# A change to a kernel

A Trainium2 kernel in Tile. Each change is traced through the code before it is run; then its result is given, and at the end why.

## The inputs

From the reference program:

~~~python
kernel_name = 'mk_sandwich_d1_jaxref_r8_2bfc5d'
~~~

The reference program's inputs, by name, type and shape:

~~~text
L0_attn_x: float32 [8, 512, 128]
L0_attn_wq: float32 [1, 128, 128]
L0_attn_wk: float32 [1, 128, 128]
L0_attn_wv: float32 [1, 128, 128]
L0_attn_wo: float32 [1, 128, 128]
L0_ffn_g1: float32 [128]
L0_ffn_g2: float32 [128]
L0_ffn_w_down: float32 [128, 64]
L0_ffn_wq: float32 [64, 64]
L0_ffn_wk: float32 [64, 64]
L0_ffn_wv: float32 [64, 64]
L0_ffn_w_up: float32 [64, 128]
L0_ffn_router_w: float32 [128, 8]
L0_ffn_w1: float32 [8, 128, 256]
L0_ffn_w2: float32 [8, 256, 128]
L0_ffn_w3: float32 [8, 128, 256]
~~~

## The kernel

This version passes the check below.

~~~python
from contextlib import ExitStack
import concourse.bass as bass
import concourse.tile as tile
from concourse import mybir
from concourse.masks import make_identity
from concourse._compat import with_exitstack
F32 = mybir.dt.float32
BF16 = mybir.dt.bfloat16
I32 = mybir.dt.int32
AF = mybir.ActivationFunctionType
ALU = mybir.AluOpType
AX = mybir.AxisListType
P = 128
EPS = 1e-5
NEG_BF = -(2.0**100)
@with_exitstack
def kernel_body(
    ctx: ExitStack,
    tc: tile.TileContext,
    x: bass.AP,
    a_wq: bass.AP,
    a_wk: bass.AP,
    a_wv: bass.AP,
    a_wo: bass.AP,
    g1: bass.AP,
    g2: bass.AP,
    w_down: bass.AP,
    f_wq: bass.AP,
    f_wk: bass.AP,
    f_wv: bass.AP,
    w_up: bass.AP,
    router_w: bass.AP,
    w1: bass.AP,
    w2: bass.AP,
    w3: bass.AP,
    rope_a: bass.AP,
    rope_f: bass.AP,
    out: bass.AP,
):
    nc = tc.nc
    B, T, D = x.shape
    NT = T // P
    L = w_down.shape[1]
    H, HD, HP = 16, 4, 32
    NG = H // 4
    HR, S9 = P // 2, 9 * HD
    SM = HR - 3
    E, _, F = w1.shape
    FC = F // P
    GB = B // 2
    GT = GB * NT
    const = ctx.enter_context(tc.tile_pool(name="const", bufs=1))
    keep = ctx.enter_context(tc.tile_pool(name="keep", bufs=1))
    work = ctx.enter_context(tc.tile_pool(name="work", bufs=2))
    deep = ctx.enter_context(tc.tile_pool(name="deep", bufs=4))
    stat = ctx.enter_context(tc.tile_pool(name="stat", bufs=2))
    dram = ctx.enter_context(tc.tile_pool(name="dram", bufs=1, space=bass.MemoryType.DRAM))
    psum = {}
    def banks(stack, **bufs):
        for name, n in bufs.items():
            psum[name] = stack.enter_context(
                tc.tile_pool(name=f"ps_{name}_{n}", bufs=n, space=bass.MemoryType.PSUM)
            )
    def wide(name):
        return psum["wide"].tile([P, 2, 512], F32, tag="wide", name=name)
    def bank(name):
        return psum["bank"].tile([P, 512], F32, tag="bank", name=name)
    x_all = keep.tile([P, B * NT, D], F32, name="x_all")
    for b in range(B):
        nc.sync.dma_start(
            out=x_all[:, b * NT : (b + 1) * NT, :],
            in_=x[b].rearrange("(t p) d -> p t d", p=P),
        )
        if b == 0:
            ropea = const.tile([P, 2, T], F32, name="ropea")
            nc.sync.dma_start(out=ropea, in_=rope_a)
    wqk = const.tile([P, 2, 2, D], F32, name="wqk")
    for i, w in enumerate((a_wq, a_wk)):
        nc.scalar.dma_start(out=wqk[:, i, 0, :], in_=w[0])
        nc.scalar.dma_start(out=wqk[:, i, 1, 0 : D // 2], in_=w[0][:, D // 2 : D])
        nc.scalar.dma_start(out=wqk[:, i, 1, D // 2 : D], in_=w[0][:, 0 : D // 2])
    wv = const.tile([P, D], F32, name="wv")
    nc.scalar.dma_start(out=wv, in_=a_wv[0])
    wo = const.tile([P, D], F32, name="wo")
    nc.scalar.dma_start(out=wo, in_=a_wo[0])
    w1s = const.tile([P, E, F], F32, name="w1s")
    w3s = const.tile([P, E, F], F32, name="w3s")
    w2s = const.tile([P, E, FC, D], F32, name="w2s")
    for s in range(2):
        es = slice(s * E // 2, (s + 1) * E // 2)
        nc.sync.dma_start(out=w1s[:, es, :], in_=w1[es].rearrange("e d f -> d e f"))
        nc.sync.dma_start(out=w3s[:, es, :], in_=w3[es].rearrange("e d f -> d e f"))
        nc.sync.dma_start(
            out=w2s[:, es, :, :], in_=w2[es].rearrange("e (c f) d -> f e c d", f=P)
        )
    ident = const.tile([P, P], F32, name="ident")
    make_identity(nc, ident)
    half = const.tile([P, 2 * GT], F32, name="half")
    nc.gpsimd.memset(half, -0.5)
    q_rows, k_rows = [], []
    for i in range(2):
        q_rows.append(keep.tile([P, H // 2, T], BF16, name=f"q_rows{i}"))
        rows = keep.tile([P, H // 2, T], BF16, name=f"k_rows{i}")
        k_rows.append(rows)
    vpads = []
    for i in range(NG):
        pad = keep.tile([P, NT, 4, HP], F32, name=f"vpad{i}")
        vpads.append(pad)
    def fill():
        for i, pad in enumerate(vpads):
            nc.gpsimd.memset(pad, 0.0)
            nc.gpsimd.memset(pad[:, :, :, i * 2 * HD + HD : i * 2 * HD + HD + 1], 1.0)
            yield
        fixed = const.tile([P // 2, 1, T], BF16, name="fixed")
        nc.gpsimd.memset(fixed[: P // 4], 1.0)
        nc.gpsimd.memset(fixed[P // 4 :], 0.0)
        for rows in k_rows:
            for h in range(2):
                at = h * HR + SM
                nc.sync.dma_start(
                    out=rows[at : at + 3], in_=fixed[:3].to_broadcast([3, H // 2, T])
                )
        for rows in q_rows + k_rows:
            for h in range(2):
                at = h * HR + S9
                nc.sync.dma_start(
                    out=rows[at : at + SM - S9],
                    in_=fixed[P // 4 : P // 4 + SM - S9].to_broadcast([SM - S9, H // 2, T]),
                )
        yield
    h_all = keep.tile([P, B * NT, D], F32, name="h_all")
    tT_all = keep.tile([P, B, T], F32, name="tT_all")
    gate_all = keep.tile([P, B * NT, E], F32, name="gate_all")
    def root(x, tag):
        n = x.shape[1]
        y = stat.tile([P, n], F32, tag=f"root_{tag}", name=f"root_{tag}")
        nc.gpsimd.tensor_tensor(y, x, half[:, :n], ALU.pow)
        return y
    def moments(src, n0, tag, n=NT):
        st = stat.tile([P, n, 6], F32, tag="bnst", name=f"bnst_{tag}_{n0}")
        mv = stat.tile([P, n, 2], F32, tag=f"mv_{tag}", name=f"mv_{tag}_{n0}")
        for i in range(n):
            nc.vector.bn_stats(st[:, i, :], src[:, n0 + i, :])
        for i in range(n):
            nc.vector.bn_aggr(mv[:, i, :], st[:, i, :])
        return mv
    def ln_stats(src, n0, tag, n=NT):
        mv = moments(src, n0, tag, n)
        ve = stat.tile([P, n], F32, tag="ve", name=f"ve_{tag}_{n0}")
        nc.vector.tensor_scalar(ve, mv[:, :, 1], EPS, None, ALU.add)
        return mv, root(ve, tag)
    def ln_apply(dst, src, st, i):
        mv, rstd = st
        nc.vector.tensor_scalar(
            dst, src, mv[:, i, 0:1], rstd[:, i : i + 1], ALU.subtract, ALU.mult
        )
    def transposed(src, name, rows=P):
        ps = bank(name)
        for t in range(NT):
            nc.tensor.transpose(ps[:rows, t * P : (t + 1) * P], src[:, t, :], ident)
        return ps
    wvo = const.tile([P, D], F32, name="wvo")
    def fuse_projections():
        ps = bank("wvo_ps")
        nc.tensor.transpose(ps[:, :P], wv, ident)
        wvT = work.tile([P, D], F32, tag="sq", name="wvT", bufs=1)
        nc.scalar.copy(wvT, ps[:, :P])
        ps = bank("wvo_ps2")
        nc.tensor.matmul(ps[:, :P], wvT, wo, start=True, stop=True)
        mean = stat.tile([P, 1], F32, tag="wvo_mean", name="wvo_mean", bufs=1)
        nc.vector.tensor_reduce(mean, ps[:, :P], AX.X, ALU.add)
        nc.vector.tensor_scalar(mean, mean, 1.0 / D, None, ALU.mult)
        nc.vector.tensor_scalar(wvo, ps[:, :P], mean, None, ALU.subtract)
    def minus_product(a, b, tag, name):
        d = stat.tile([P, b.shape[1]], F32, tag=tag, name=name)
        nc.gpsimd.tensor_tensor(d, a, b, ALU.mult)
        nc.gpsimd.tensor_scalar(d, d, -1.0, None, ALU.mult)
        return d
    x_stats, h_scale = {}, {}
    def stats_x(b):
        mv, rstd = ln_stats(x_all, b * NT, "x")
        x_stats[b] = minus_product(mv[:, :, 0], rstd, "shift_x", f"shift_x_{b}"), rstd
    class Wide:
        def __init__(self, b):
            self.b = b
            self.tiles = slice(b * NT, (b + 1) * NT)
            self.probs, self.roped = [], []
        def norm(self):
            b = self.b
            shift, rstd = x_stats.pop(b)
            self.xn = work.tile([P, NT, D], F32, tag="xn", name=f"xn_{b}")
            for t in range(NT):
                nc.scalar.activation(
                    self.xn[:, t, :],
                    x_all[:, b * NT + t, :],
                    AF.Identity,
                    bias=shift[:, t : t + 1],
                    scale=rstd[:, t : t + 1],
                )
        def turn(self):
            ps = transposed(self.xn, f"xnT_ps_{self.b}")
            self.xnT = work.tile([P, T], F32, tag="xnT", name=f"xnT_{self.b}")
            nc.scalar.copy(self.xnT, ps)
        def project(self, i):
            b = self.b
            pq = wide(f"pq_{b}_{i}")
            for s in range(2):
                nc.tensor.matmul(pq[:, s, :], wqk[:, i, s, :], self.xnT, start=True, stop=True)
            two = deep.tile([P, 2, T], F32, tag="pk", name=f"two_{b}_{i}", bufs=5)
            nc.vector.tensor_tensor(two, pq, ropea, ALU.mult)
            r = work.tile([P, T], F32, tag=f"roped{i}", name=f"roped_{b}_{i}", bufs=1)
            nc.gpsimd.tensor_tensor(r, two[:, 0, :], two[:, 1, :], ALU.add)
            self.roped.append(r)
        def values(self):
            pv = bank(f"pv_{self.b}")
            for t in range(NT):
                nc.tensor.matmul(
                    pv[:, t * P : (t + 1) * P],
                    self.xnT[:, t * P : (t + 1) * P],
                    wvo,
                    start=True,
                    stop=True,
                )
            self.v = work.tile([P, NT, D], F32, tag="v", name=f"v_{self.b}")
            nc.scalar.copy(self.v, pv.rearrange("p (t d) -> p t d", d=D))
        def scores(self, half):
            b = self.b
            q, k = self.roped
            if half == 0:
                self.sums = work.tile([P, NT], F32, tag="sums", name=f"sums_{b}")
            sc = wide(f"sc_{b}_{half}")
            for i in range(2):
                t = 2 * half + i
                n = (t + 1) * P
                nc.tensor.matmul(sc[:, i, :n], q[:, t * P : n], k[:, :n], start=True, stop=False)
                nc.tensor.matmul(sc[:, i, t * P : n], ident_bf, mask_a, start=False, stop=True)
            for i in range(2):
                t = 2 * half + i
                n = (t + 1) * P
                nmax = deep.tile([P, 1], F32, tag="nmax", name=f"nmax_{b}_{t}")
                nc.vector.tensor_reduce(nmax, sc[:, i, :n], AX.X, ALU.max, negate=True)
                p = deep.tile([P, T], F32, tag="p", name=f"p_{b}_{t}")
                nc.scalar.activation(
                    p[:, :n],
                    sc[:, i, :n],
                    AF.Exp,
                    bias=nmax,
                    accum_out=self.sums[:, t : t + 1],
                )
                self.probs.append(p)
        def turn_probs(self, *tiles):
            b = self.b
            if 0 in tiles:
                self.pT = work.tile([P, 10 * P], F32, tag="pT", name=f"pT_{b}", bufs=1)
            parts = [(t, j) for t in tiles for j in range(t + 1)]
            n, at = len(parts) * P, tiles[0] * (tiles[0] + 1) // 2 * P
            ps = bank(f"pT_ps_{b}_{tiles[0]}")
            for i, (t, j) in enumerate(parts):
                nc.tensor.transpose(
                    ps[:, i * P : (i + 1) * P], self.probs[t][:, j * P : (j + 1) * P], ident
                )
            nc.scalar.copy(self.pT[:, at : at + n], ps[:, :n])
        def weigh(self):
            self.pr = bank(f"pr_{self.b}")
            for t in range(NT):
                for j in range(t + 1):
                    at = (t * (t + 1) // 2 + j) * P
                    nc.tensor.matmul(
                        self.pr[:, t * P : (t + 1) * P],
                        self.pT[:, at : at + P],
                        self.v[:, j, :],
                        start=(j == 0),
                        stop=(j == t),
                    )
            self.rinv = work.tile([P, NT], F32, tag="rinv", name=f"rinv_{self.b}")
            nc.vector.reciprocal(self.rinv, self.sums)
            nc.vector.tensor_tensor(
                h_all[:, self.tiles, :],
                self.pr.rearrange("p (t d) -> p t d", d=D),
                self.rinv.unsqueeze(2).to_broadcast([P, NT, D]),
                ALU.mult,
            )
        def norm_result(self):
            self.r = ln_stats(h_all, self.b * NT, "r")[1]
        def add(self):
            n0 = self.b * NT
            for t in range(NT):
                nc.vector.scalar_tensor_tensor(
                    x_all[:, n0 + t, :],
                    h_all[:, n0 + t, :],
                    self.r[:, t : t + 1],
                    x_all[:, n0 + t, :],
                    ALU.mult,
                    ALU.add,
                )
        def close(self):
            self.norm_result()
            yield
            self.add()
            yield
            self.norm_sum()
            yield
        def norm_sum(self):
            b = self.b
            mv = moments(x_all, b * NT, "h")
            ve = stat.tile([P, 2 * NT], F32, tag="ve2", name=f"ve2_{b}")
            nc.vector.tensor_scalar(ve[:, :NT], mv[:, :, 1], EPS, None, ALU.add)
            nc.vector.tensor_scalar(ve[:, NT:], mv[:, :, 1], 1.0 + EPS, EPS**2, ALU.mult, ALU.add)
            kept = keep.tile([P, 2, 2 * NT], F32, name=f"h_scale_{b}")
            nc.gpsimd.tensor_tensor(kept[:, 0, :], ve, half[:, : 2 * NT], ALU.pow)
            for i in range(2):
                at = slice(i * NT, (i + 1) * NT)
                nc.gpsimd.tensor_tensor(kept[:, 1, at], mv[:, :, 0], kept[:, 0, at], ALU.mult)
            nc.gpsimd.tensor_scalar(kept[:, 1, :], kept[:, 1, :], -1.0, None, ALU.mult)
            h_scale[b] = kept
    batches = [Wide(b) for b in range(B)]
    with tc.manual_schedule():
        stats_x(0)
        batches[0].norm()
        stats_x(1)
    wdown = const.tile([P, L], F32, name="wdown")
    nc.gpsimd.dma_start(out=wdown, in_=w_down)
    wqkv = const.tile([L, 3, L], F32, name="wqkv")
    for i, w in enumerate((f_wq, f_wk, f_wv)):
        nc.gpsimd.dma_start(out=wqkv[:, i, :], in_=w)
    wup = const.tile([L, D], F32, name="wup")
    nc.gpsimd.dma_start(out=wup, in_=w_up)
    wr = const.tile([P, E], F32, name="wr")
    nc.gpsimd.dma_start(out=wr, in_=router_w)
    g1c = const.tile([P, 1], F32, name="g1c")
    nc.gpsimd.dma_start(out=g1c, in_=g1.rearrange("(p o) -> p o", o=1))
    g2c = const.tile([P, 1], F32, name="g2c")
    nc.gpsimd.dma_start(out=g2c, in_=g2.rearrange("(p o) -> p o", o=1))
    ropef = const.tile([P, NT, 2, HD], F32, name="ropef")
    nc.gpsimd.dma_start(out=ropef, in_=rope_f.rearrange("(t p) s d -> p t s d", p=P))
    ident_bf = const.tile([P, P], BF16, name="ident_bf")
    nc.vector.tensor_copy(ident_bf, ident)
    mask_a = const.tile([P, P], BF16, name="mask_a")
    nc.gpsimd.memset(mask_a, 0.0)
    nc.gpsimd.affine_select(
        out=mask_a,
        in_=mask_a,
        compare_op=ALU.is_ge,
        fill=NEG_BF,
        base=0,
        pattern=[[-1, P]],
        channel_multiplier=1,
    )
    def half_masks(name, sign):
        m = const.tile([P, 2, P], BF16, name=name)
        nc.gpsimd.memset(m, 0.0)
        for i in range(2):
            for h in range(2):
                at = m[i * HR : (i + 1) * HR, h, :]
                nc.gpsimd.affine_select(
                    out=at,
                    in_=at,
                    compare_op=ALU.is_ge,
                    fill=NEG_BF,
                    base=sign * HR * h,
                    pattern=[[-sign, P]],
                    channel_multiplier=sign,
                )
        return m
    mask_q = half_masks("mask_q", -1)
    mask_k = half_masks("mask_k", 1)
    order = const.tile([P, E], F32, name="order")
    for e in range(E):
        nc.gpsimd.memset(order[:, e : e + 1], float(E - e))
    def split(thirds, x, r):
        a, b, c = thirds
        nc.gpsimd.tensor_copy(a, x)
        nc.gpsimd.tensor_tensor(r, x, a, ALU.subtract)
        yield
        nc.gpsimd.tensor_copy(b, r)
        nc.gpsimd.tensor_tensor(c, r, b, ALU.subtract)
    made = {}
    def scaled(dst, b, t, i):
        nc.gpsimd.tensor_scalar(
            dst,
            x_all[:, b * NT + t, :],
            h_scale[b][:, 0, i + t : i + t + 1],
            h_scale[b][:, 1, i + t : i + t + 1],
            ALU.mult,
            ALU.add,
        )
    wg = const.tile([P, 3, L], F32, name="wg")
    wqk4 = const.tile([P, 2, 2, HD, H], F32, name="wqk4")
    rope4 = const.tile([P, 2, T], F32, name="rope4")
    def prepare():
        ps = bank("wdT_ps")
        nc.tensor.transpose(ps[:L, :P], wdown, ident)
        wdT = work.tile([L, D], F32, tag="cT", name="wdT", bufs=1)
        nc.scalar.copy(wdT, ps[:L, :P])
        yield
        ps = bank("wg_ps")
        nc.tensor.matmul(
            ps[:, : 3 * L], wdT, wqkv.rearrange("l a n -> l (a n)"), start=True, stop=True
        )
        nc.scalar.activation(
            wg.rearrange("p a n -> p (a n)"), ps[:, : 3 * L], AF.Copy, scale=g1c
        )
        yield
        for s in range(2):
            for i in range(2):
                for d in range(HD):
                    nc.gpsimd.tensor_copy(
                        wqk4[:, s, i, d, :].rearrange("p (g c) -> p c g", g=NG),
                        wg[:, i, :].rearrange("p (c g d) -> p c g d", g=NG, d=HD)[
                            :, :, :, d ^ s
                        ],
                    )
            yield
        wide4 = work.tile([P, NT * 2, P], F32, tag="two4", name="rope_wide", bufs=1)
        for i in range(2):
            nc.vector.tensor_copy(
                wide4[:, :, i * L : (i + 1) * L].rearrange("p n (d h) -> p n d h", h=H),
                ropef.rearrange("p t s d -> p (t s) d").unsqueeze(3).to_broadcast(
                    [P, NT * 2, HD, H]
                ),
            )
            yield
        for s in range(2):
            ps = transposed(wide4[:, s::2, :], f"rope_ps_{s}")
            nc.scalar.copy(rope4[:, s, :], ps)
            yield
    def queue(b):
        return nc.sync if b < 2 else nc.gpsimd
    def ffn_front(b):
        hs = work.tile([P, NT, D], F32, tag="hs", name=f"hs_{b}", bufs=1)
        for t in range(NT):
            scaled(hs[:, t, :], b, t, NT)
            if t % 2:
                yield
        yield
        ps = transposed(hs, f"hT_ps_{b}")
        hT = work.tile([P, T], F32, tag="hT", name=f"hT_{b}", bufs=1)
        nc.scalar.copy(hT, ps)
        yield
        yield
        pqk = wide(f"pqk_{b}")
        for s in range(2):
            nc.tensor.matmul(
                pqk[:, s, :],
                wqk4[:, s].rearrange("p i d h -> p (i d h)"),
                hT,
                start=True,
                stop=True,
            )
        two = work.tile([P, 2, T], F32, tag="two4", name=f"two4_{b}", bufs=1)
        nc.vector.tensor_tensor(two, pqk, rope4, ALU.mult)
        yield
        pv = bank(f"pvs_{b}")
        for t in range(NT):
            nc.tensor.matmul(
                pv[:, t * L : (t + 1) * L],
                hT[:, t * P : (t + 1) * P],
                wg[:, 2, :],
                start=True,
                stop=True,
            )
        vs = work.tile([P, NT, H, HD], F32, tag="vs", name=f"vs_{b}", bufs=3)
        nc.scalar.copy(vs, pv[:, : NT * L].rearrange("p (t h d) -> p t h d", h=H, d=HD))
        rot = work.tile([P, T], F32, tag="hs", name=f"rot_{b}", bufs=1)
        nc.gpsimd.tensor_tensor(rot, two[:, 0, :], two[:, 1, :], ALU.add)
        yield
        thirds = work.tile([P, 3, T], BF16, tag="thirds", name=f"thirds_{b}", bufs=1)
        left = work.tile([P, 2, T], F32, tag="two4", name=f"left_{b}", bufs=1)
        yield from split([thirds[:, i, :] for i in range(3)], rot, left[:, 0, :])
        q_dram = dram.tile([3, 3, HD, H, T], BF16, name=f"q_dram_{b}")
        k_dram = dram.tile([3, 3, HD, H, T], BF16, name=f"k_dram_{b}")
        for r in range(3):
            for dst, src in (
                (q_dram[r], thirds[:L, r : r + 1, :].to_broadcast([L, 3, T])),
                (k_dram[r], thirds[L:]),
            ):
                queue(b).dma_start(out=dst.rearrange("a d h t -> (d h) a t"), in_=src)
            yield
        made[b] = q_dram, k_dram, vs
    def load_rows(b):
        for rows, src in zip((q_rows[b % 2], k_rows[b % 2]), made[b][0:2]):
            halves = src.rearrange("r a d (p i) t -> i (r a d) p t", i=2)
            for i in range(2):
                queue(b).dma_start(out=rows[i * HR : i * HR + S9], in_=halves[i])
    class Unit:
        def __init__(self, n):
            self.b, self.g = divmod(n, NG)
            self.n = n
            self.name = f"{self.b}_{self.g}"
            self.q, self.k = q_rows[self.b % 2], k_rows[self.b % 2]
            self.p = {}
            self.sc = {}
        def values(self):
            nc.gpsimd.tensor_copy(
                vpads[self.g][:, :, :, self.g * 2 * HD : self.g * 2 * HD + HD],
                made[self.b][2][:, :, self.g :: NG, :],
            )
        def mask(self, out, which, i):
            at = slice(i * HR, (i + 1) * HR)
            for h in range(2):
                nc.tensor.matmul(
                    out[:, :, h * HR : (h + 1) * HR],
                    which[at, h, :],
                    ident_bf[at, at].unsqueeze(1).to_broadcast([HR, out.shape[1], HR]),
                    start=False,
                    stop=(h == 1),
                )
        def rowwise(self, parts):
            if parts == ((NT - 1, 0),):
                self.nm = work.tile([P, 2, 2, NT], F32, tag="nm", name=f"nm_{self.name}")
            sc = self.sc[parts] = wide(f"sm_{self.name}_{parts[0][0]}_{parts[0][1]}")
            c, ends = 0, []
            for t, pair in parts:
                n = (t + 1) * P
                for i in range(2):
                    at = slice(i * HR, i * HR + SM)
                    nc.tensor.matmul(
                        sc[:, i, c : c + n],
                        self.q[at, 2 * self.g + pair, t * P : n],
                        self.k[at, 2 * self.g + pair, :n],
                        start=(c == 0),
                        stop=False,
                    )
                c += n
                ends.append(c // P - 1)
            for i in range(2):
                blocks = sc[:, i, :].rearrange("p (c n) -> p c n", n=P)
                self.mask(blocks[:, ends[0] :: max(ends[-1] - ends[0], 1), :], mask_q, i)
        def highest(self, parts):
            sc = self.sc.pop(parts)
            c = 0
            if len({t for t, _ in parts}) == 1:
                parts = ((parts[0][0], tuple(pair for _, pair in parts)),)
            for t, pair in parts:
                pairs = pair if isinstance(pair, tuple) else (pair,)
                n, w = (t + 1) * P, len(pairs)
                nc.vector.tensor_reduce(
                    self.nm[:, :, pairs[0] : pairs[0] + w, t],
                    sc[:, :, c : c + w * n].rearrange("p i (c n) -> p i c n", n=n),
                    AX.X,
                    ALU.max,
                    negate=True,
                )
                c += w * n
        def lower(self):
            self.m3 = work.tile([P, 2, 3, 2, NT], BF16, tag="m3", name=f"m3_{self.name}")
            left = work.tile([P, 2, 2, NT], F32, tag="nmr", name=f"nmr_{self.name}")
            for _ in split([self.m3[:, :, k] for k in range(3)], self.nm, left):
                pass
        def turn_m(self):
            n = 2 * 3 * 2 * NT
            ps = psum["bank"].tile([P, 2, T], BF16, tag="bank", name=f"m3T_{self.name}_ps")
            nc.tensor.transpose(
                ps[:n, 0, :P], self.m3.rearrange("p i k c t -> p (i k c t)"), ident_bf
            )
            m3T = work.tile([n, P], BF16, tag="m3T", name=f"m3T_{self.name}")
            nc.scalar.copy(m3T, ps[:n, 0, :P])
            for i in range(2):
                for k in range(3):
                    at, row = (3 * i + k) * 2 * NT, i * HR + SM + k
                    nc.sync.dma_start(
                        out=self.q[row : row + 1, 2 * self.g : 2 * self.g + 2, :].rearrange(
                            "r p (t c) -> r (p t) c", c=P
                        ),
                        in_=m3T[at : at + 2 * NT, :],
                    )
        def columnwise(self, parts):
            sc = self.sc[parts] = wide(f"sT_{self.name}_{parts[0][0]}_{parts[0][1]}")
            c = 0
            for j, pair in parts:
                n = T - j * P
                for i in range(2):
                    at = slice(i * HR, (i + 1) * HR)
                    nc.tensor.matmul(
                        sc[:, i, c : c + n],
                        self.k[at, 2 * self.g + pair, j * P : (j + 1) * P],
                        self.q[at, 2 * self.g + pair, j * P :],
                        start=(c == 0),
                        stop=False,
                    )
                last = c
                c += n
            for i in range(2):
                blocks = sc[:, i, : last + P].rearrange("p (c n) -> p c n", n=P)
                self.mask(blocks[:, :: max(last // P, 1), :], mask_k, i)
        def weights(self, parts):
            sc = self.sc.pop(parts)
            p = deep.tile(
                [P, 2, T], F32, tag="pk", name=f"pk_{self.name}_{parts[0][0]}_{parts[0][1]}", bufs=5
            )
            c = 0
            for j, pair in parts:
                last, c = c, c + T - j * P
                self.p[j, pair] = p[:, :, last:c]
            nc.scalar.activation(p[:, :, :c], sc[:, :, :c], AF.Exp, scale=HD**-0.5)
        def weigh(self, j):
            if (self.g, j) == (0, 0):
                made[self.b] += (psum["po"].tile([P, T], F32, tag="po", name=f"po_{self.b}"),)
            po = made[self.b][3]
            for h in range(4):
                nc.tensor.matmul(
                    po[h * HP : (h + 1) * HP, j * P :],
                    vpads[self.g][:, j, h, :],
                    self.p[j, h // 2][:, h % 2, :],
                    start=(self.g == 0 and j == 0),
                    stop=(self.g == NG - 1 and j == 2),
                )
    def ffn_back(b):
        po = made.pop(b)[3]
        oT = work.tile([P, T], F32, tag="oT", name=f"foT_{b}", bufs=1)
        nc.scalar.copy(oT, po)
        return back_steps(b, oT)
    def back_steps(b, oT):
        for t in range(NT):
            scaled(h_all[:, b * NT + t, :], b, t, 0)
            if t % 2:
                yield
        pn = bank(f"pn_{b}")
        for t in range(NT):
            nc.tensor.transpose(pn[:, t * P : (t + 1) * P], oT[:, t * P : (t + 1) * P], ident)
        pn8 = pn.rearrange("p (n d) -> p n d", d=2 * HD)
        rinv = work.tile([P, NT * H], F32, tag="frinv", name=f"frinv_{b}")
        nc.vector.reciprocal(rinv, pn8[:, :, HD])
        o_nat = work.tile([P, NT, L], F32, tag="o_nat", name=f"o_nat_{b}", bufs=1)
        nc.vector.tensor_tensor(
            o_nat.rearrange("p t (h d) -> p (t h) d", d=HD),
            pn8[:, :, 0:HD],
            rinv.unsqueeze(2).to_broadcast([P, NT * H, HD]),
            ALU.mult,
        )
        yield
        ps = transposed(o_nat, f"onT_ps_{b}", rows=L)
        onT = work.tile([L, T], F32, tag="cT", name=f"onT_{b}", bufs=1)
        nc.scalar.copy(onT, ps[:L, :])
        yield
        pu = bank(f"pu_{b}")
        for t in range(NT):
            nc.tensor.matmul(
                pu[:, t * P : (t + 1) * P], onT[:, t * P : (t + 1) * P], wup, start=True, stop=True
            )
        n = slice(b * NT, (b + 1) * NT)
        nc.vector.tensor_tensor(
            h_all[:, n, :], h_all[:, n, :], pu.rearrange("p (t d) -> p t d", d=D), ALU.add
        )
        yield
        yield from normed(b)
    logits_all = keep.tile([P, B * NT, E], F32, name="logits_all")
    def normed(b):
        n = slice(b * NT, (b + 1) * NT)
        sq = work.tile([P, NT, D], F32, tag="hs", name=f"sq_{b}", bufs=1)
        nc.gpsimd.tensor_tensor(sq, h_all[:, n, :], h_all[:, n, :], ALU.mult)
        w = D // 2
        while w > 0:
            dst = sq[:, :, :w]
            if w == 1:
                ss = stat.tile([P, NT], F32, tag="ss", name=f"ss_{b}")
                dst = ss.unsqueeze(2)
            nc.gpsimd.tensor_tensor(dst, sq[:, :, :w], sq[:, :, w : 2 * w], ALU.add)
            w //= 2
        nc.gpsimd.tensor_scalar(ss, ss, 1.0 / D, EPS, ALU.mult, ALU.add)
        rs = root(ss, "t")
        yield
        yield
        ts = work.tile([P, NT, D], F32, tag="xn", name=f"ts_{b}")
        for t in range(NT):
            nc.gpsimd.tensor_scalar(
                ts[:, t, :], h_all[:, b * NT + t, :], rs[:, t : t + 1], None, ALU.mult
            )
            if t % 2:
                yield
        yield
        yield
        ps = transposed(ts, f"tT_ps_{b}")
        nc.scalar.activation(tT_all[:, b, :], ps, AF.Copy, scale=g2c)
        yield
        pl = bank(f"pl_{b}")
        for t in range(NT):
            nc.tensor.matmul(
                pl[:, t * E : (t + 1) * E],
                tT_all[:, b, t * P : (t + 1) * P],
                wr,
                start=True,
                stop=True,
            )
        nc.vector.tensor_copy(
            logits_all[:, n, :], pl[:, : NT * E].rearrange("p (t e) -> p t e", e=E)
        )
        yield
        if b % GB == GB - 1:
            later.append(route(b // GB))
    def route(gr):
        n0 = gr * GT
        logits = logits_all[:, n0 : n0 + GT, :]
        def tmp(tag):
            return work.tile([P, GT, E], F32, tag=tag, name=f"{tag}_{gr}", bufs=1)
        def one(tag):
            return work.tile([P, GT], F32, tag=tag, name=f"{tag}_{gr}")
        def spread(a):
            return a.unsqueeze(2).to_broadcast([P, GT, E])
        orders = order.unsqueeze(1).to_broadcast([P, GT, E])
        tt, red = nc.vector.tensor_tensor, nc.vector.tensor_reduce
        top = one("top")
        red(top, logits, AX.X, ALU.max)
        tt(logits, logits, spread(top), ALU.subtract)
        probs = tmp("probs")
        nc.scalar.activation(probs, logits, AF.Exp)
        yield
        total = one("total")
        red(total, probs, AX.X, ALU.add)
        rtotal = one("rtotal")
        nc.vector.reciprocal(rtotal, total)
        yield
        tt(probs, probs, spread(rtotal), ALU.mult)
        def first_of_largest(src, n):
            m, oh = one(f"m{n}"), tmp(f"oh{n}")
            found.extend((m, oh))
            red(m, src, AX.X, ALU.max)
            eq = tmp("eq")
            yield
            tt(eq, src, spread(m), ALU.is_equal)
            tt(eq, eq, orders, ALU.mult)
            yield
            f = one("f")
            red(f, eq, AX.X, ALU.max)
            tt(oh, eq, spread(f), ALU.is_equal)
            yield
        found = []
        yield from first_of_largest(probs, 1)
        rest = tmp("rest")
        nc.vector.scalar_tensor_tensor(rest, found[1], -2.0, probs, ALU.mult, ALU.add)
        yield from first_of_largest(rest, 2)
        m1, oh1, m2, oh2 = found
        tt(oh1, oh1, oh2, ALU.add)
        tt(oh1, oh1, probs, ALU.mult)
        yield
        tt(m1, m1, m2, ALU.add)
        rm = one("rm")
        nc.vector.reciprocal(rm, m1)
        tt(gate_all[:, n0 : n0 + GT, :], oh1, spread(rm), ALU.mult)
    def experts(b):
        def hidden(e):
            hid = deep.tile([P, FC, T], F32, tag="pk", name=f"hid_{b}_{e}", bufs=5)
            for c in range(FC):
                ph = wide(f"ph_{b}_{e}_{c}")
                for i, w in enumerate((w1s, w3s)):
                    nc.tensor.matmul(
                        ph[:, i, :],
                        w[:, e, c * P : (c + 1) * P],
                        tT_all[:, b, :],
                        start=True,
                        stop=True,
                    )
                sil = deep.tile([P, T], F32, tag="p", name=f"sil_{b}_{e}_{c}")
                nc.scalar.activation(sil, ph[:, 0, :], AF.Silu)
                nc.vector.tensor_tensor(hid[:, c, :], sil, ph[:, 1, :], ALU.mult)
            return hid
        def collect(e, hid):
            py = bank(f"py_{b}_{e}")
            for t in range(NT):
                for c in range(FC):
                    nc.tensor.matmul(
                        py[:, t * P : (t + 1) * P],
                        hid[:, c, t * P : (t + 1) * P],
                        w2s[:, e, c, :],
                        start=(c == 0),
                        stop=(c == FC - 1),
                    )
            for t in range(NT):
                n = b * NT + t
                nc.vector.scalar_tensor_tensor(
                    h_all[:, n, :],
                    py[:, t * P : (t + 1) * P],
                    gate_all[:, n, e : e + 1],
                    h_all[:, n, :],
                    ALU.mult,
                    ALU.add,
                )
        pending = None
        for e in range(E):
            hid = hidden(e)
            yield
            if pending is not None:
                collect(*pending)
                yield
            pending = (e, hid)
        collect(*pending)
    def finish(b):
        st = ln_stats(h_all, b * NT, "o", NT)
        y = work.tile([P, NT, D], F32, tag="xn", name=f"y_{b}")
        for t in range(NT):
            ln_apply(y[:, t, :], h_all[:, b * NT + t, :], st, t)
        nc.gpsimd.tensor_tensor(y, y, x_all[:, b * NT : (b + 1) * NT, :], ALU.add)
        nc.sync.dma_start(out=out[b].rearrange("(t p) d -> p t d", p=P), in_=y)
    fronts, backs, later = [], [], []
    def step(tasks):
        while tasks:
            try:
                next(tasks[0])
                return True
            except StopIteration:
                tasks.pop(0)
    def aside():
        turns[0] ^= 1
        a, b = (fronts, backs) if turns[0] else (backs, fronts)
        step(a) or step(b) or step(later)
    turns = [0]
    N = B * NG
    units = [Unit(n) for n in range(N)]
    def period(n):
        def of(i):
            return units[i] if 0 <= i < N else None
        before, u, nxt, v = of(n - 1), of(n), of(n + 1), of(n + 2)
        if u and u.g == 1 and u.b + 2 < B:
            fronts.append(ffn_front(u.b + 2))
        def both(rows, unit, parts):
            if v:
                v.rowwise(rows)
            if unit:
                unit.columnwise(parts)
            if v:
                v.highest(rows)
            if unit:
                unit.weights(parts)
        both(((3, 0),), before, ((2, 0), (2, 1)))
        if before:
            before.weigh(1)
        yield
        both(((3, 1),), None, None)
        if before:
            before.weigh(3)
        if nxt:
            nxt.turn_m()
        yield
        both(((2, 0), (0, 0)), u, ((0, 0),))
        if before:
            before.weigh(2)
            if before.g == NG - 1:
                backs.append(ffn_back(before.b))
        if u and u.g == 0 and 0 < u.b < B - 1:
            load_rows(u.b + 1)
        yield
        both(((2, 1), (0, 1)), u, ((0, 1),))
        yield
        both(((1, 0), (1, 1)), u, ((1, 0), (3, 0)))
        if v:
            v.lower()
            v.values()
        yield
        if u:
            u.columnwise(((1, 1), (3, 1)))
            u.weights(((1, 1), (3, 1)))
        yield
        if u:
            u.weigh(0)
        yield
    def wide_attention():
        for b in range(B + 1):
            u = batches[b] if b < B else None
            nxt = batches[b + 1] if b + 1 < B else None
            v = batches[b - 1] if b > 0 else None
            w = batches[b - 2] if 0 <= b - 2 < CLOSED else None
            if nxt:
                nxt.norm()
            if w:
                w.norm_result()
            if u:
                u.project(0)
            if v:
                v.turn_probs(0, 1)
            if u:
                u.project(1)
            yield
            if b == 0:
                fuse_projections()
            if v:
                v.turn_probs(2)
                v.turn_probs(3)
            if w:
                w.add()
            if u:
                u.values()
            if w:
                w.norm_sum()
            yield
            if v:
                v.weigh()
            if b + 2 < B:
                stats_x(b + 2)
            if nxt:
                nxt.turn()
            if u:
                u.scores(0)
            yield
            if u:
                u.scores(1)
            yield
    def front_and_rows(b):
        yield from ffn_front(b)
        yield
        load_rows(b)
    CLOSED = 3
    setup = [prepare(), fill()]
    first = [front_and_rows(0)]
    units_begin = [period(-2), period(-1)]
    begun = period(0)
    with tc.manual_schedule():
        banks(ctx, wide=3)
        with ExitStack() as stage:
            banks(stage, bank=2)
            batches[0].turn()
            fronts.append(front_and_rows(1))
            for i, _ in enumerate(wide_attention()):
                b = i // 4
                if b < 3:
                    step(setup)
                    step(setup)
                elif b < 5:
                    step(first)
                    step(first)
                else:
                    step(first)
                    step(fronts)
                    if b > 5 or i % 4 > 1:
                        step(units_begin)
            for _ in range(6):
                step(fronts)
                step(units_begin) or next(begun)
    closes = [batches[b].close() for b in range(CLOSED, B)]
    banks(ctx, bank=1, po=1)
    with tc.manual_schedule():
        for n in range(N + 1):
            for _ in period(n) if n else begun:
                aside()
            step(closes)
        for _ in experts(0):
            aside()
        while fronts or backs or later:
            aside()
    for b in range(1, B):
        for _ in experts(b):
            pass
        finish(b - 1)
    finish(B - 1)
_INS = [
    "L0_attn_x",
    "L0_attn_wq",
    "L0_attn_wk",
    "L0_attn_wv",
    "L0_attn_wo",
    "L0_ffn_g1",
    "L0_ffn_g2",
    "L0_ffn_w_down",
    "L0_ffn_wq",
    "L0_ffn_wk",
    "L0_ffn_wv",
    "L0_ffn_w_up",
    "L0_ffn_router_w",
    "L0_ffn_w1",
    "L0_ffn_w2",
    "L0_ffn_w3",
]
_OUTS = [((8, 512, 128), "float32")]
def _tables(length, width, head):
    import numpy as np
    f = np.float32
    pos = np.arange(length, dtype=f)
    half = width // 2
    freq = np.power(f(10000.0), -np.arange(half, dtype=f) / f(half)).astype(f)
    rad = (freq[:, None] * pos[None, :]).astype(f)
    cos, sin = np.cos(rad), np.sin(rad)
    mult = f(width ** (-0.5))
    rope_a = np.stack([np.concatenate([cos, cos]), np.concatenate([-sin, sin])], axis=1) * mult
    inv = (f(1.0) / np.power(f(10000.0), np.arange(0, head, 2, dtype=f) / f(head))).astype(f)
    ang = (pos[:, None] * inv[None, :]).astype(f)
    cos, sin = np.repeat(np.cos(ang), 2, axis=1), np.repeat(np.sin(ang), 2, axis=1)
    sin[:, 0::2] *= -1
    rope_f = np.stack([cos, sin], axis=1)
    return np.ascontiguousarray(rope_a, dtype=f), np.ascontiguousarray(rope_f, dtype=f)
def kernel(**inputs):
    import numpy as _np
    import concourse.bacc as _bacc
    import concourse.tile as _tile
    from concourse import mybir as _mybir
    from concourse.bass_utils import run_bass_kernel_spmd as _run
    nc = _bacc.Bacc("TRN2", target_bir_lowering=False, num_devices=1)
    arrays, args = {}, []
    _, length, width = inputs["L0_attn_x"].shape
    rope_a, rope_f = _tables(length, width, inputs["L0_ffn_wq"].shape[0] // 16)
    given = [(name, inputs[name]) for name in _INS] + [("rope_a", rope_a), ("rope_f", rope_f)]
    for name, value in given:
        a = _np.ascontiguousarray(value)
        arrays[f"in_{name}_dram"] = a
        args.append(nc.dram_tensor(f"in_{name}_dram", a.shape, _mybir.dt.from_np(a.dtype), kind="ExternalInput").ap())
    for i, (shape, dtype) in enumerate(_OUTS):
        dt = _mybir.dt.from_np(_np.dtype(dtype))
        args.append(nc.dram_tensor(f"out_{i}_dram", shape, dt, kind="ExternalOutput").ap())
    with _tile.TileContext(nc) as tc:
        kernel_body(tc, *args)
    r = _run(nc, [arrays], core_ids=[0])
    got = tuple(r.results[0][f"out_{i}_dram"] for i in range(len(_OUTS)))
    return got[0]
~~~

## The check

Each version is built for the chip and then run in the instruction-level simulator with its race detector on. The run must end, and the outputs must be finite and agree with the reference within bounds. A version can fail by a data race, a semaphore race, a deadlock, NaN or inf, wrong values, a read of memory that it has not written, or a refusal by the build. The simulator fills memory that was never written with NaN and refuses most reads of bytes that still belong to an earlier tile. Tile gives a tile its slot at its first write; tiles of one tag take their slots in the order in which the code first writes them, while other ready work may be reordered; a deadlock over slots is found when the kernel is built. The race detector takes semaphore waits and drains, with what follows from them, as order. Queue order serves between TensorE's matmuls and transposes, except in the row-tile case below; on another engine it does not order a compute instruction's write after an earlier compute instruction's read, whatever the distance. It also counts as data races, when nothing orders them, two engines on one PSUM bank and 32-partition quadrant, reads included; two matmuls from different row tiles of one tiling mode into one bank and quadrant; and two Pool instructions in which different Q7 cores both read or both write the same 16 partitions, the cores being counted from each operand's start partition. A wait on an engine's compute instruction covers its earlier compute instructions. Most reads of SBUF or PSUM bytes last written under another tensor's name are refused, padding included.

## Change 1, to the kernel above

~~~diff
--- before.py
+++ after.py
@@ -647,7 +647,7 @@
     logits_all = keep.tile([P, B * NT, E], F32, name="logits_all")
     def normed(b):
         n = slice(b * NT, (b + 1) * NT)
-        sq = work.tile([P, NT, D], F32, tag="hs", name=f"sq_{b}", bufs=1)
+        sq = work.tile([P, NT, D], F32, tag="roped0", name=f"sq_{b}", bufs=1)
         nc.gpsimd.tensor_tensor(sq, h_all[:, n, :], h_all[:, n, :], ALU.mult)
         w = D // 2
         while w > 0:
@@ -756,7 +756,12 @@
             return hid
         def collect(e, hid):
             py = bank(f"py_{b}_{e}")
+            end = py
+            if (b, e) == (B - 1, E - 1):
+                end = psum["po"].tile([P, T], F32, tag="po", name="py_end")
             for t in range(NT):
+                if t == NT // 2:
+                    py, before = end, py
                 for c in range(FC):
                     nc.tensor.matmul(
                         py[:, t * P : (t + 1) * P],
@@ -769,7 +774,7 @@
                 n = b * NT + t
                 nc.vector.scalar_tensor_tensor(
                     h_all[:, n, :],
-                    py[:, t * P : (t + 1) * P],
+                    (before if t < NT // 2 else py)[:, t * P : (t + 1) * P],
                     gate_all[:, n, e : e + 1],
                     h_all[:, n, :],
                     ALU.mult,
@@ -825,13 +830,14 @@
         if before:
             before.weigh(1)
         yield
-        both(((3, 1),), None, None)
+        both(((3, 1),), u, ((0, 0),))
+        if nxt:
+            nxt.turn_m()
+        yield
         if before:
             before.weigh(3)
-        if nxt:
-            nxt.turn_m()
-        yield
-        both(((2, 0), (0, 0)), u, ((0, 0),))
+        yield
+        both(((2, 0), (0, 0)), u, ((0, 1),))
         if before:
             before.weigh(2)
             if before.g == NG - 1:
@@ -839,16 +845,12 @@
         if u and u.g == 0 and 0 < u.b < B - 1:
             load_rows(u.b + 1)
         yield
-        both(((2, 1), (0, 1)), u, ((0, 1),))
-        yield
-        both(((1, 0), (1, 1)), u, ((1, 0), (3, 0)))
+        both(((2, 1), (0, 1)), u, ((1, 0), (3, 0)))
+        yield
+        both(((1, 0), (1, 1)), u, ((1, 1), (3, 1)))
         if v:
             v.lower()
             v.values()
-        yield
-        if u:
-            u.columnwise(((1, 1), (3, 1)))
-            u.weights(((1, 1), (3, 1)))
         yield
         if u:
             u.weigh(0)
@@ -928,10 +930,14 @@
     closes = [batches[b].close() for b in range(CLOSED, B)]
     banks(ctx, bank=1, po=1)
     with tc.manual_schedule():
-        for n in range(N + 1):
+        for n in range(N):
             for _ in period(n) if n else begun:
                 aside()
             step(closes)
+        rest = period(N)
+        for _ in range(4):
+            next(rest)
+            aside()
         for _ in experts(0):
             aside()
         while fronts or backs or later:
@@ -940,7 +946,17 @@
         for _ in experts(b):
             pass
         finish(b - 1)
-    finish(B - 1)
+    NH = NT // 2
+    y = work.tile([P, NT, D], F32, tag="xn", name="y_end")
+    for i, engine in enumerate((nc.gpsimd, nc.vector)):
+        n0, at = (B - 1) * NT + i * NH, slice(i * NH, (i + 1) * NH)
+        st = ln_stats(h_all, n0, "o", NH)
+        for t in range(NH):
+            ln_apply(y[:, i * NH + t, :], h_all[:, n0 + t, :], st, t)
+        engine.tensor_tensor(y[:, at, :], y[:, at, :], x_all[:, n0 : n0 + NH, :], ALU.add)
+        nc.sync.dma_start(
+            out=out[B - 1].rearrange("(t p) d -> p t d", p=P)[:, at, :], in_=y[:, at, :]
+        )
 _INS = [
     "L0_attn_x",
     "L0_attn_wq",
~~~

### Trace

Step 1. The hunks in order.
- `normed`: `sq` moves from tag `hs` to tag `roped0`, both `bufs=1` in `work`.
- `collect`: for (B-1, E-1) the columns t=2,3 go to `py_end`, tag `po`, one bank; the reads select `before` or `py`.
- `period`: the columnwise parts move one segment earlier, `turn_m` now follows the second `both`, `before.weigh(3)` gets its own segment, and the sixth `both` takes `((1,1),(3,1))`.
- Main loop: `range(N)`, then four `next(rest)` of `period(N)`.
- Tail: the last batch is finished in two halves through one tile `y_end`, tag `xn`, with statistics of width NH=2.

Step 2. Does `sq` fit and find its slot free? `roped_{b}_0` is [P,T] F32, 2048 bytes per partition; `sq` is NT·D = 512 F32, also 2048. The last reader of a roped tile is `scores(1)` of batch 7, written in the second `manual_schedule` block. The first back is appended in period 4 of the third block. Successive `sq` tiles come only from `backs`, which `step` runs one at a time, and the last fold writes `ss` before the generator yields. Tag `hs` is left to `hs_b` and `rot_b` of the fronts, also serial. No cycle arises.

Step 3. `collect`. For an ordinary expert `end = py`, so at t=2 `py, before = end, py` leaves both names on one tile. For the last expert `py` holds columns 0..255 and `py_end` columns 256..511. The vector reads at t=0,1 take `before`, at t=2,3 take `py`, each within what was written. Every t has its own `start=(c == 0)` group, closed before the next opens; the clear of a bank's bits harms no open group. Is the `po` slot free? Its last tile is `po_7`, read by `nc.scalar.copy(oT, po)` in `ffn_back(7)`, which must occur in `rest` (step 7). PSUM stays at 3·2+1+1 = 8 banks.

Step 4. `period`, data dependencies for middle n, with u=n, before=n-1, nxt=n+1, v=n+2. New order:
- s1: rows (3,0), before (2,0)(2,1), `weigh(1)`.
- s2: rows (3,1), u (0,0), `nxt.turn_m`.
- s3: `weigh(3)`.
- s4: rows (2,0)(0,0), u (0,1), `weigh(2)`.
- s5: rows (2,1)(0,1), u (1,0)(3,0).
- s6: rows (1,0)(1,1), u (1,1)(3,1), `lower`, `values`.
- s7: `weigh(0)`.

The columnwise of (0,0) now comes in s2; are the maxima rows of unit n there? `turn_m` for it was in s2 of period n-1, with its `m3` from s6 of period n-2. `weigh(0)` needs p[0,0], p[0,1]: s2 and s4. `weigh(1)` and `weigh(3)` need s5 and s6 of the previous period. `weigh(2)` needs s1. All five row parts precede `lower`. The j order into `po` is still 0,1,3,2, so start on j=0 and stop on j=2 remain first and last. `self.sc` keys of rows and columns belong to different units and are popped inside `both`.

Step 5. Tag `pk`, five slots, program order fixed by `manual_schedule`. Tiles per period: A=(2,*), B=(0,0), C=(0,1), D=(1,0)(3,0), E=(1,1)(3,1). At A' the previous A went with `weigh(2)`, B and C with `weigh(0)`; D, E live. B' makes four live, before `weigh(3)`. After `weigh(3)`, D and E are free; C' gives A',B',C'. D' and E' come after `weigh(2)` frees A'. The peak is four, and in strict rotation each tile's predecessor in its slot is also released earlier in the text. In period 0 only B..E are written, after the last `two_7_*` was read.
Wide tiles: `both` holds two of three, and an aside comes only between segments, when none is open. `bank` tiles are written and read without a yield between.

Step 6. Row buffers and `vpads`. `load_rows(u.b+1)` in s4 overwrites the rows of batch u.b-1, last read by before's columnwise in s1. The `turn_m` DMAs write groups of nxt, disjoint from u's groups read in s2. `v.values()` writes the pad of group v.g, last used by unit n-2, whose `weigh(2)` lay in period n-1.
Is `made[b+1]` present at `load_rows`? `ffn_front(b+2)` is appended at g=1 and has about 11 yields; 21+3 asides follow before the next batch's s4. At most about nine steps of a back still share them, about 20 in all. That closes, with one more aside than formerly.
The slots of `po`: `ffn_back` copies in s4, the next batch's `weigh(0)` writes in s7.

Step 7. Yield counts. The period still has seven yields. The wide loop gives `units_begin` 2+12 = 14 steps, exactly periods -2 and -1; the six following calls advance `begun` six times, through s6. The remaining s7 is `weigh(0)`, which creates `po` after `banks(ctx, bank=1, po=1)`.
`period(N)`: u, nxt and v are None. Four nexts run s1 columnwise and `weigh(1)`, s2 nothing, s3 `weigh(3)`, s4 `weigh(2)` and `backs.append(ffn_back(7))`. Nothing of substance stands after that yield. This also closes the `po` question of step 3.
`closes` needs 15 steps; 32 remain. Batch 3's scale is ready by period 2, before `ffn_front(3)` at period 5; batch 7's by period 14, before period 21. Route(0), about ten steps, has idle asides in batches 6 and 7, well before `experts(0)` reads `gate_all`.

Step 8. The tail. i=0: n0=28, i=1: n0=30. `moments` reads h_all 28,29 and 30,31; the name `bnst_o_30` is new. Tiles [P,2,6], [P,2,2], [P,2] share tags with larger ones, sized to the maximum. `root` uses `half[:, :2]`. `ln_apply` indexes mv at t=0,1 and writes y slots 0..3, each once. The additions read y and x_all 28..31, SBUF only, legal on Pool and Vector. All operands start at partition 0, so Q7 core ownership and Vector quadrants match. Each DMA reads the half just added; the output slices are disjoint and cover all four. No new Python name shadows one that a closure uses: `rest` and `before` are local where used elsewhere, and `y`, `st`, `at` are local in each function.

Step 9. Row tiles: `columnwise` and `mask` write bank i from row half i, so two row tiles never share a bank within a tile; between tenants of a slot stands the Vector or Scalar reader. `weigh` uses column tiles only. `py_end` follows the Scalar copy of `po_7`, a tracked dependency.

Step 10. Weighing. No fault was found. The riskiest new access is the columnwise read of u (0,0) in s2, closed by `nxt.turn_m()` in the previous period's s2; next is `py_end` in the `po` bank, closed by the copy in `ffn_back`. The residual doubt is a slot-order effect of the shifted interleaving of fronts and backs. The forecast is a pass.

Verdict before the run: it passes the check (chance of passing: 90 in 100).

### Result

The version passed the check. It also gave the right result on a Trainium2 chip.

## Why change 1 passed

A near version deadlocked:

~~~text
DeadlockException: Deadlock detected!
Tile sq_0_2288 (needed by I-2289, InstTensorTensor from kernel.py::651) is waiting for a slot of tag 'hs' of pool 'work' (bufs=1); all of that tag's slots are held by hs_3_2281.
If the tiles on a line above must be live at the same time, raise bufs= for their tag or give some of them another tag.
  line 1013, in kernel: with _tile.TileContext(nc) as tc:
~~~

From that version to this one:

~~~diff
--- before.py
+++ after.py
@@ -648,5 +648,5 @@
     def normed(b):
         n = slice(b * NT, (b + 1) * NT)
-        sq = work.tile([P, NT, D], F32, tag="hs", name=f"sq_{b}", bufs=1)
+        sq = work.tile([P, NT, D], F32, tag="roped0", name=f"sq_{b}", bufs=1)
         nc.gpsimd.tensor_tensor(sq, h_all[:, n, :], h_all[:, n, :], ALU.mult)
         w = D // 2
~~~

The easiest break was the one-slot tag of `sq`. Under `manual_schedule`, `aside` alternates `fronts` and `backs`. A front writes `hs` and reaches `transposed(hs, ...)` only in its fourth step; a back step placed between would need the same slot.

The near version still has `tag="hs"` for `sq`. Its message has `sq_0` waiting for `hs` while `hs_3` holds the slot, so the transposes that would free it stand later in the fixed order.

The code shows the pairing. `ffn_back(0)` is appended in the fourth segment of period 4 and gets four asides there. The first aside of period 5 is the 30th and takes its fifth step. The next starts `ffn_front(3)`, which writes `hs_3`, and the one after it enters `normed(0)`.

Before the change the append stood in the third segment. Five asides followed, so the 30th wrote and finished `sq_0` before `hs_3`. That protected the shared tag.

`tag="roped0"` removes the dependence. Its last tenant is read in `scores(1)` of batch 7, in the earlier block, and each `sq` is consumed before `normed` first yields.

The trace in hindsight. Step 2 decided it: it finds `roped0` free before the first back and the backs serial. It never worked out why `hs` would fail, and step 10 ranked other accesses as riskiest, though step 6 noticed that the same shift puts one more aside before `load_rows`.

Step 1 is false in "the sixth `both` takes `((1,1),(3,1))`": `period` now has five `both` calls, and that one is the fifth, in the sixth segment. Its "the columnwise parts move one segment earlier" is also false: only `((0, 0),)` of `u` moves, from the third segment to the second, while the other columnwise parts keep their segments and the row parts from `((2, 0), (0, 0))` on move one segment later.

The pass settles step 10's doubt about the "shifted interleaving of fronts and backs" for this version. No step rested on left-out lines.

To carry over. When segments of a hand-ordered schedule with alternating generators are moved, count the turns again and check every one-slot tag that both generators write: a tile held across a yield blocks the other's first write.
